# A change to a kernel

A Trainium2 kernel in raw Bass. Each change is traced through the code before it is run; then its result is given, and at the end why.

## The inputs

From the reference program:

~~~python
kernel_name = 'mk_adj_resnorm_d1_adj_r2_20b569'
_drawn_inputs = setup_inputs
def setup_inputs(seed: int=0):
    np.random.seed(seed)
    _w = jnp.asarray
    def _rec_inputs():
        import jax
        import jax.numpy as jnp
        _gk = jax.random.key(seed)
        x = 0.0002141 + 1 * jax.random.normal(jax.random.fold_in(_gk, 1), (8192, 128), jnp.float32)
        _a = jax.random.bernoulli(jax.random.fold_in(_gk, 2), 0.000976562, (8192, 8192))
        _a = jnp.logical_or(_a, jnp.swapaxes(_a, -1, -2))
        _a = jnp.logical_or(_a, jnp.eye(8192, dtype=bool))
        adj = _a.astype(jnp.int32)
        return (x, adj)
    x, adj = _rec_inputs()
    def _L0_gnn_setup():
        import jax, jax.numpy as jnp
        import numpy as np
        N, IN_DIM, OUT_DIM, K = (3072, 128, 32, 4)
        NEG_SLOPE = 0.2
        key = jax.random.key(seed)
        k1, k2, k3, k4 = jax.random.split(key, 4)
        h = jax.random.normal(k1, (N, IN_DIM), dtype=jnp.float32)
        adj = jax.random.randint(k2, (N, N), 0, 2, dtype=jnp.int32)
        W = jax.random.normal(k3, (OUT_DIM * K, IN_DIM), dtype=jnp.float32) * (1.414 / np.sqrt(IN_DIM))
        a = jax.random.normal(k4, (K, 2 * OUT_DIM), dtype=jnp.float32) * (1.414 / np.sqrt(OUT_DIM))
        return {'h': h, 'adj': adj, 'W': W, 'a': a}
    _L0_gnn_all = _L0_gnn_setup()
    _L0_gnn_in = {k: v for k, v in _L0_gnn_all.items() if k in ('W', 'a')}
    del _L0_gnn_all
    return {'x': x, 'adj': adj, 'L0_gnn_W': _L0_gnn_in['W'], 'L0_gnn_a': _L0_gnn_in['a']}
def setup_inputs(seed=0):
    import zlib
    import numpy as np
    out = dict(_drawn_inputs(seed))
    spreads = {}
    factors = {}
    for name, (base, spread) in spreads.items():
        noise = np.random.default_rng([zlib.crc32(name.encode()), seed]).standard_normal(out[name].shape)
        drawn = base * np.exp(spread * noise) if base else spread * noise
        out[name] = jnp.asarray(drawn.astype(out[name].dtype))
    for name, factor in factors.items():
        out[name] = (out[name] * factor).astype(out[name].dtype)
    return out
~~~

## The kernel

This version passes the check below.

~~~python
from contextlib import ExitStack
import concourse.bass as bass
from concourse import mybir
def gat_layernorm(nc, x, adj, W, a, out):
    fp32, bf16, fp16, i32 = mybir.dt.float32, mybir.dt.bfloat16, mybir.dt.float16, mybir.dt.int32
    u8, i8, fp8 = mybir.dt.uint8, mybir.dt.int8, mybir.dt.float8e4
    ALU = mybir.AluOpType
    ACT = mybir.ActivationFunctionType
    AX = mybir.AxisListType
    P = 128
    N, D_IN = x.shape
    HEADS, D_OUT = a.shape[0], a.shape[1] // 2
    D_ALL = HEADS * D_OUT
    SLOPE, EPS = 0.2, 1e-5
    STEEP = 2.0 ** 40
    EXPONENT_BITS = 0x7F800000
    TINY = 1e-37
    ONES = 0x01010101
    U, E = 2, 2
    IB = U * E
    ROWS = IB * P
    GROUPS = N // ROWS
    QUADS = N // ROWS
    JB = N // P
    XT = N // ROWS
    NA = 4
    N8 = 2
    NS = 4
    NL = 2
    WORDS = ROWS * IB // 4
    HC = D_OUT + 1
    BP, FP = 3, 2
    BC, FC = BP * HC, FP * HC
    CH = BC + FC
    CHUNKS = IB * HEADS
    PER_BANK = 512 // CH
    BANKS = -(-CHUNKS // PER_BANK)
    USED = PER_BANK * CH
    PC = D_ALL + 2 * HEADS
    TJ = 512 // (HEADS * HC)
    UNITS = -(-JB // TJ)
    NU = BANKS // 2
    NX = 4
    DVE_TILES = [(3, 3), (2, 3)]
    POOL_TILES = [(3, 2), (2, 2), (1, 2), (3, 1), (2, 1)]
    ACT_TILES = [(n, h) for n in range(IB) for h in range(HEADS) if (n, h) not in DVE_TILES + POOL_TILES]
    ctx = ExitStack()
    with ctx:
        def sb(name, shape, dt):
            return ctx.enter_context(nc.sbuf_tensor(name, shape, dt))
        def sem(name):
            return ctx.enter_context(nc.semaphore(name))
        G_words = sb("G", [P, JB, HEADS * BC], bf16)
        G = G_words[:, :, :].rearrange("p j (h s c) -> p j h s c", h=HEADS, s=BP)
        F = sb("F", [P, JB, HEADS, FP, HC], fp16)
        s_all = sb("s_all", [P, 2, HEADS, ROWS], fp32)
        adj_t = sb("adj_t", [P, NA, IB, ROWS], i32)
        edge = sb("edge", [P, N8, IB, ROWS], i8)
        step = sb("step", [P, NS, HEADS, WORDS], i32)
        rest = sb("rest", [P, NL, HEADS, WORDS], i32)
        xr = sb("xr", [P, 2, IB, D_IN], fp32)
        res, y = xr[:, 0], xr[:, 1]
        edge16 = edge[:, :, :, :].bitcast(bf16)
        step_u8, step_f8, rest_f8 = (
            t[:, :, :, :].bitcast(dt).rearrange("p n h (u i e) -> p n h u i e", u=U, e=E)
            for t, dt in ((step, u8), (step, fp8), (rest, fp8)))
        S_words = step[:, :, :, :].rearrange("p n h w -> p (n h w)").bitcast(fp32)
        w_sb, identf, proj = S_words[:, 0:D_IN], S_words[:, D_IN:D_IN + P], S_words[:, D_IN + P:D_IN + P + PC]
        a_blk = sb("a_blk", [P, 2 * HEADS], fp32)
        identb = sb("identb", [P, P], bf16)
        zeros = sb("zeros", [P, 2], bf16)
        a_col = sb("a_col", [P, 2], fp32)
        sd = sb("sd", [P, 2, JB, HEADS], fp32)
        d_steep, d_neg = sd[:, 0], sd[:, 1]
        x_sb = adj_t[:, :, :, :].rearrange("p n b r -> p (n b r)").bitcast(fp32).rearrange(
            "p (t b f) -> p t b f", t=XT, b=IB)
        Bv, Fv = (s_all[:, 1, h, 0:JB * HEADS].rearrange("p (j h) -> p j h", h=HEADS) for h in range(2))
        alpha = sb("alpha", [P, JB, HEADS], fp32)
        beta = sb("beta", [P, JB, HEADS], fp32)
        d_part = sb("d_part", [P, HEADS], fp32)
        d_max = sb("d_max", [P, HEADS], fp32)
        wh_part = sb("wh_part", [P, 2 * XT], fp32)
        wh_big = sb("wh_big", [P, 2], fp32)
        sigma = sb("sigma", [P, 2], fp32)
        late = sb("late", [P, CHUNKS * CH], fp32)
        xT = late[:, 0:NX * ROWS].rearrange("p (n r) -> p n r", n=NX)
        zs = late[:, 0:JB * HEADS].rearrange("p (j h) -> p j h", h=HEADS)
        left = late[:, JB * HEADS:JB * HEADS + NU * TJ * HEADS * HC].rearrange("p (n j h c) -> p n j h c", n=NU, h=HEADS, c=HC)
        s_rows = late[:, NX * ROWS:NX * ROWS + 2 * P].rearrange("p (n r) -> p n r", n=2)
        acc_sb = late[:, :].rearrange("p (k c) -> p k c", c=CH)
        rden = sb("rden", [P, IB, HEADS], fp32)
        stats = sb("stats", [P, IB, 6], fp32)
        mv = sb("mv", [P, IB, 2], fp32)
        rstd = sb("rstd", [P, IB], fp32)
        eps_t = sb("eps_t", [P, 1], fp32)
        shift = sb("shift", [P, IB], fp32)
        half_t = sb("half_t", [P, IB], fp32)
        Wh = G_words[:, :, :].bitcast(fp32)[:, :, 0:HEADS * HC].rearrange("p j (h c) -> p j h c", h=HEADS)
        bank = [ctx.enter_context(nc.psum_tensor(f"bank{n}", [P, 512], fp32)) for n in range(8)]
        acc, tr = bank[0:BANKS], bank[BANKS:8]
        wide_G, wide_F = ([acc[2 * n + k][:, 0:TJ * HEADS * HC].rearrange("p (j h c) -> p j h c", h=HEADS, c=HC)
                           for n in range(NU)] for k in range(2))
        edgeT16 = [t[:, :].bitcast(bf16).rearrange("p (u i) -> p u i", u=U) for t in tr]
        edgeT8 = [t[:, :].bitcast(i8).rearrange("p (u i e) -> p u i e", u=U, e=E) for t in tr]
        edgeT = [t[:, :].bitcast(i32).unsqueeze(1).to_broadcast([P, HEADS, WORDS]) for t in tr]
        sT = nc.dram_tensor("sT_scratch", [HEADS, N], fp32, kind="Internal").ap()
        x_v = x.rearrange("(t u p e) f -> t p u e f", u=U, p=P, e=E)
        o_v = out.rearrange("(t u p e) f -> t p u e f", u=U, p=P, e=E)
        adj_v = adj.rearrange("(g u p e) (q n) -> g q p u e n", u=U, p=P, e=E, n=ROWS)
        sT_v = sT.rearrange("h (t n) -> t h n", n=ROWS)
        sT_rows = sT.rearrange("h (n j p) -> n j h p", n=2, p=P)
        def blocks(t):
            return t.rearrange("p (u e) f -> p u e f", u=U)
        consts_set = sem("consts_set")
        w_loaded = sem("w_loaded")
        a_set = sem("a_set")
        x_loaded = [sem(f"x_loaded{n}") for n in range(XT)]
        xT_psum = sem("xT_psum")
        xT_copied = sem("xT_copied")
        wT_psum = sem("wT_psum")
        proj_set = sem("proj_set")
        wh_psum = sem("wh_psum")
        wh_copied = sem("wh_copied")
        sT_psum = sem("sT_psum")
        s_copied = sem("s_copied")
        s_stored = sem("s_stored")
        s_loaded = [sem(f"s_loaded{n}") for n in range(2)]
        d_part_set = sem("d_part_set")
        d_max_set = sem("d_max_set")
        args_set = sem("args_set")
        d_set = sem("d_set")
        exps_set = sem("exps_set")
        wide_set = sem("wide_set")
        G0_set = sem("G0_set")
        F0_set = sem("F0_set")
        left_set = sem("left_set")
        G1_set = sem("G1_set")
        G2_set = sem("G2_set")
        f_set = sem("f_set")
        adj_loaded = [sem(f"adj_loaded{n}") for n in range(NA)]
        edge_set = sem("edge_set")
        transposed = sem("transposed")
        act_compared = sem("act_compared")
        pool_compared = sem("pool_compared")
        dve_compared = sem("dve_compared")
        step_set = sem("step_set")
        rest_set = sem("rest_set")
        rest_done = sem("rest_done")
        acc_done = sem("acc_done")
        acc_act = sem("acc_act")
        res_loaded = sem("res_loaded")
        var_set = sem("var_set")
        low_set = sem("low_set")
        top_set = sem("top_set")
        rden_set = sem("rden_set")
        sum_set = sem("sum_set")
        rstd_set = sem("rstd_set")
        shift_set = sem("shift_set")
        y_set = sem("y_set")
        stored = sem("stored")
        dve_chain = sem("dve_chain")
        def chunks_of(b):
            return min(PER_BANK, CHUNKS - b * PER_BANK)
        def quad_no(g, q):
            return g * QUADS + q
        def unit(m):
            return slice(m * TJ, min(m * TJ + TJ, JB))
        def at(eng, n):
            return n if isinstance(n, int) else eng.snap(n)
        block = ctx.enter_context(nc.Block())
        LEAD = 4
        CLOSING = (2, 3, 4, 5, 6, 7, 9, 10)
        S_QUADS = (6, 8, 10, 12)
        SCALED = 15
        def done(n):
            return n + LEAD
        @block.sync
        def _(sync):
            sync.sem_inc(stored, 16 * LEAD)
            sync.dma_start(w_sb, W[:, :]).then_inc(w_loaded, 16)
            for side in range(2):
                sync.dma_start(a_col[:, side:side + 1], a[:, side * D_OUT:(side + 1) * D_OUT].rearrange("h (c o) -> h c o", o=1)
                               ).then_inc(w_loaded, 16)
            for t in range(XT):
                sync.dma_start(blocks(x_sb[:, t]), x_v[t]).then_inc(x_loaded[t], 16)
            def load_s(g, n, h):
                src = sT_v[g, h:h + 1].unsqueeze(0).to_broadcast([P, 1, ROWS])
                sync.dma_start(s_all[:, n, h:h + 1], src).then_inc(s_loaded[n], 16)
            def load_adj(g, q):
                k = quad_no(g, q)
                if k < NA:
                    sync.wait_ge(xT_psum, (k + 1) * XT // NA)
                else:
                    sync.wait_ge(edge_set, k - NA + 1)
                for u in range(U):
                    sync.dma_start(adj_t[:, q % NA, u * E:(u + 1) * E], adj_v[g, q, :, u]).then_inc(adj_loaded[q % NA], 16)
            def store_rows(g):
                sync.wait_ge(y_set, done(g + 1))
                sync.dma_start(o_v[g], blocks(y)).then_inc(stored, 16)
            def load_rows(g):
                sync.dma_start(blocks(res), x_v[g]).then_inc(res_loaded, 16)
            for g in range(GROUPS):
                for q in range(QUADS):
                    load_adj(g, q)
                    if g == 0 and q + 1 == NA:
                        for n in range(2):
                            sync.wait_ge(s_copied, n + 1)
                            sync.dma_start(sT_rows[n], s_rows[:, n]).then_inc(s_stored, 16)
                        sync.wait_ge(s_stored, 32)
                        for h in range(HEADS):
                            load_s(0, 0, h)
                    if q == 4 and g > 0:
                        if g > 1:
                            store_rows(g - 2)
                        load_rows(g - 1)
                    if q in S_QUADS and g + 1 < GROUPS:
                        if g == 0:
                            sync.wait_ge(wide_set, UNITS)
                        else:
                            sync.wait_ge(rest_done, quad_no(g, 0))
                        load_s(g + 1, (g + 1) % 2, S_QUADS.index(q))
            store_rows(GROUPS - 2)
            load_rows(GROUPS - 1)
            store_rows(GROUPS - 1)
            sync.wait_ge(stored, 16 * done(GROUPS))
        @block.gpsimd
        def _(pool):
            nc.gpsimd.memset(a_blk[:, :], 0.0)
            nc.gpsimd.memset(zeros[:, :], 0.0)
            nc.gpsimd.memset(eps_t[:, :], EPS)
            nc.gpsimd.memset(half_t[:, :], -0.5)
            nc.gpsimd.memset(Wh[:, :, :, D_OUT], 1.0)
            nc.gpsimd.memset(identb[:, :], 0.0)
            nc.gpsimd.memset(identf, 0.0).then_inc(consts_set, 1)
            pool.wait_ge(consts_set, 1)
            nc.gpsimd.affine_select(out=identb[:, :], in_=identb[:, :], compare_op=ALU.not_equal, fill=1.0,
                                    base=0, pattern=[[-1, P]], channel_multiplier=1).then_inc(consts_set, 1)
            nc.gpsimd.affine_select(out=identf, in_=identf, compare_op=ALU.not_equal, fill=1.0,
                                    base=0, pattern=[[-1, P]], channel_multiplier=1).then_inc(consts_set, 1)
            def take_edges(k):
                pool.wait_ge(adj_loaded[k % NA], 16 * U * (k // NA + 1))
                if k >= N8:
                    pool.wait_ge(transposed, k - N8 + 1)
                nc.gpsimd.tensor_scalar(edge[:, k % N8], adj_t[:, k % NA], 1.0, -1.0, ALU.min, ALU.max).then_inc(edge_set, 1)
            def close(g, part):
                top, low = acc_sb[:, :, 0:HC], acc_sb[:, :, BC:BC + HC]
                def per_row(v, width):
                    return v.rearrange("p b h -> p (b h)").unsqueeze(2).to_broadcast([P, CHUNKS, width])
                rows = slice(g * IB, (g + 1) * IB)
                if part == 0:
                    pool.wait_ge(acc_act, done((g + 2) * BANKS))
                    nc.gpsimd.tensor_tensor(low, low, acc_sb[:, :, BC + HC:CH], ALU.add).then_inc(low_set, 1)
                elif part == 1:
                    nc.gpsimd.tensor_tensor(top, top, acc_sb[:, :, HC:2 * HC], ALU.add).then_inc(top_set, 1)
                elif part == 2:
                    pool.wait_ge(low_set, 2 * g + 1)
                    nc.gpsimd.tensor_tensor(low, low, per_row(beta[:, rows, :], HC), ALU.mult).then_inc(low_set, 1)
                elif part == 3:
                    pool.wait_ge(top_set, 4 * g + 1)
                    nc.gpsimd.tensor_tensor(top, top, acc_sb[:, :, 2 * HC:BC], ALU.add).then_inc(top_set, 1)
                elif part == 4:
                    pool.wait_ge(top_set, 4 * g + 2)
                    nc.gpsimd.tensor_tensor(top, top, per_row(alpha[:, rows, :], HC), ALU.mult).then_inc(top_set, 1)
                elif part == 5:
                    pool.wait_ge(top_set, 4 * g + 3)
                    pool.wait_ge(low_set, 2 * g + 2)
                    nc.gpsimd.tensor_tensor(top, top, low, ALU.add).then_inc(top_set, 1)
                elif part == 6:
                    pool.wait_ge(rden_set, g + 1)
                    pool.wait_ge(stored, 16 * done(g))
                    nc.gpsimd.tensor_tensor(y.rearrange("p b (h c) -> p (b h) c", h=HEADS), top[:, :, 0:D_OUT],
                                            per_row(rden[:, :, :], D_OUT), ALU.mult).then_inc(sum_set, 1)
                else:
                    pool.wait_ge(sum_set, 2 * g + 1)
                    pool.wait_ge(res_loaded, 16 * g + 16)
                    nc.gpsimd.tensor_tensor(y, y, res, ALU.add).then_inc(sum_set, 1)
            def inverse_deviation(g):
                pool.wait_ge(var_set, done(g + 1))
                nc.gpsimd.tensor_tensor(rstd[:, :], mv[:, :, 1], half_t[:, :], ALU.pow).then_inc(rstd_set, 1)
            for k in range(N8):
                take_edges(k)
            pool.wait_ge(d_part_set, 1)
            nc.gpsimd.partition_all_reduce(d_max[:, :], d_part[:, :], P, bass.bass_isa.ReduceOp.max).then_inc(d_max_set, 1)
            pool.wait_ge(d_part_set, 2)
            nc.gpsimd.partition_all_reduce(wh_big[:, 1:2], wh_big[:, 0:1], P, bass.bass_isa.ReduceOp.max).then_inc(d_max_set, 1)
            for m in range(UNITS):
                pool.wait_ge(G1_set, m + 1)
                blk = unit(m)
                nc.gpsimd.tensor_tensor(G[:, blk, :, 2, :], left[:, m % NU, 0:blk.stop - blk.start], G[:, blk, :, 1, :],
                                        ALU.subtract).then_inc(G2_set, 1)
            pool.wait_ge(d_set, 1)
            for g in range(GROUPS):
                if POOL_TILES:
                    pool.wait_ge(s_loaded[g % 2], 16 * HEADS * (g // 2 + 1))
                for q in range(QUADS):
                    k = quad_no(g, q)
                    if POOL_TILES:
                        if k >= NS:
                            pool.wait_ge(rest_done, k - NS + 1)
                        for n, h in POOL_TILES:
                            last = nc.gpsimd.tensor_scalar(step_u8[:, k % NS, h, n // E, :, n % E], s_all[:, g % 2, h],
                                                           STEEP, d_steep[:, q * IB + n, h:h + 1], ALU.mult, ALU.add)
                        last.then_inc(pool_compared, 1)
                    if k + N8 < GROUPS * QUADS:
                        take_edges(k + N8)
                    if q in CLOSING and g > 0:
                        close(g - 1, CLOSING.index(q))
                    if q == 13 and g > 0:
                        inverse_deviation(g - 1)
            for part in range(len(CLOSING)):
                close(GROUPS - 1, part)
            inverse_deviation(GROUPS - 1)
        @block.scalar
        def _(act):
            act.sem_inc(acc_act, BANKS + LEAD)
            act.sem_inc(y_set, LEAD)
            act.wait_ge(consts_set, 1)
            nc.scalar.activation(sigma[:, 0:1], eps_t[:, :], ACT.Exp)
            def copy_x(t):
                act.wait_ge(xT_psum, t + 1)
                if t >= NX:
                    act.wait_ge(wh_psum, t - NX + 1)
                nc.scalar.copy(xT[:, t % NX], tr[t % 2][:, :]).then_inc(xT_copied, 1)
            for t in range(XT):
                copy_x(t)
                if t == 1:
                    act.wait_ge(wT_psum, 1)
                    nc.scalar.copy(proj, acc[BANKS - 1][:, 0:PC]).then_inc(proj_set, 1)
            act.wait_ge(args_set, 1)
            nc.scalar.activation(Fv[:, :, :], Bv[:, :, :], ACT.Exp, scale=SLOPE).then_inc(exps_set, 1)
            act.wait_ge(exps_set, 1)
            nc.scalar.activation(Bv[:, :, :], Bv[:, :, :], ACT.Exp).then_inc(exps_set, 1)
            for n in range(2):
                act.wait_ge(sT_psum, n + 1)
                nc.scalar.copy(s_rows[:, n], tr[n][:, 0:P]).then_inc(s_copied, 1)
            act.wait_ge(args_set, 2)
            nc.scalar.activation(alpha[:, :, :], alpha[:, :, :], ACT.Exp)
            nc.scalar.activation(beta[:, :, :], beta[:, :, :], ACT.Exp).then_inc(exps_set, 1)
            def second_part(m):
                act.wait_ge(left_set, m + 1)
                blk = unit(m)
                nc.scalar.copy(G[:, blk, :, 1, :], left[:, m % NU, 0:blk.stop - blk.start]).then_inc(G1_set, 1)
            for m in range(UNITS):
                act.wait_ge(wide_set, m + 1)
                blk = unit(m)
                n = blk.stop - blk.start
                nc.scalar.copy(G[:, blk, :, 0, :], wide_G[m % NU][:, 0:n]).then_inc(G0_set, 1)
                nc.scalar.copy(F[:, blk, :, 0, :], wide_F[m % NU][:, 0:n]).then_inc(F0_set, 1)
                if m > 0:
                    second_part(m - 1)
            second_part(UNITS - 1)
            def take_sums(g):
                act.wait_ge(var_set, done(g))
                for b in range(BANKS):
                    n_ch = chunks_of(b)
                    act.wait_ge(acc_done, at(act, g * BANKS + b + 1))
                    nc.scalar.copy(late[:, b * USED:b * USED + n_ch * CH], acc[b][:, 0:n_ch * CH]).then_inc(acc_act, 1)
            def normalise(g):
                act.wait_ge(shift_set, g + 1)
                for b in range(IB):
                    last = nc.scalar.activation(y[:, b], y[:, b], ACT.Identity, scale=rstd[:, b:b + 1],
                                                bias=shift[:, b:b + 1])
                last.then_inc(y_set, 1)
            def group(g, n, first=False):
                act.wait_ge(s_loaded[n], 8 * HEADS * (g + 2 - n))
                for q in range(QUADS):
                    if not first or q >= NS:
                        act.wait_ge(rest_done, at(act, quad_no(g, q) - NS + 1))
                    for b, h in ACT_TILES:
                        last = nc.scalar.activation(step_u8[:, q % NS, h, b // E, :, b % E], s_all[:, n, h], ACT.Sigmoid,
                                                    scale=STEEP, bias=d_steep[:, q * IB + b, h:h + 1])
                    last.then_inc(act_compared, 1)
                    if q == 1 and not first:
                        take_sums(g - 1)
                    if q == SCALED and not first:
                        normalise(g - 1)
            act.wait_ge(d_set, 1)
            group(0, 0, first=True)
            with act.Fori(0, GROUPS // 2 - 1) as u:
                g = 2 * u + 1
                group(g, 1)
                group(g + 1, 0)
            group(GROUPS - 1, 1)
            take_sums(GROUPS - 1)
            normalise(GROUPS - 1)
        @block.vector
        def _(dve):
            links = [0]
            def link(ins):
                links[0] += 1
                ins.then_inc(dve_chain, 1)
                return links[0]
            dve.sem_inc(var_set, LEAD)
            dve.wait_ge(consts_set, 1)
            dve.wait_ge(w_loaded, 48)
            for h in range(HEADS):
                rows = slice(h * D_OUT, (h + 1) * D_OUT)
                last = nc.vector.tensor_copy(a_blk[rows, :].rearrange("p (s h) -> p s h", s=2)[:, :, h], a_col[rows, :])
            last.then_inc(a_set, 1)
            for t in range(XT):
                dve.wait_ge(wh_psum, t + 1)
                for half in range(2):
                    src = acc[2 * (t % NU) + half][:, 0:2 * PC].rearrange("p (b c) -> p b c", b=2)
                    nc.vector.tensor_copy(Wh[:, t * IB + 2 * half:t * IB + 2 * half + 2, :, 0:D_OUT],
                                          src[:, :, 0:D_ALL].rearrange("p b (h c) -> p b h c", h=HEADS))
                    nc.vector.tensor_reduce(wh_part[:, 2 * t + half:2 * t + half + 1], src[:, :, 0:D_ALL], AX.XY,
                                            ALU.max, apply_absolute_value=True)
                    last = nc.vector.tensor_copy(sd[:, :, t * IB + 2 * half:t * IB + 2 * half + 2, :],
                                                 src[:, :, D_ALL:PC].rearrange("p b (s h) -> p s b h", s=2))
                last.then_inc(wh_copied, 1)
            dve.wait_ge(wh_copied, XT)
            s_c, d_c = sd[:, 0], sd[:, 1]
            dve.wait_ge(dve_chain, link(nc.vector.tensor_reduce(wh_big[:, 0:1], wh_part[:, :], AX.X, ALU.max)))
            nc.vector.tensor_reduce(d_part[:, :], d_c.rearrange("p j h -> p h j"), AX.X, ALU.max).then_inc(d_part_set, 1)
            nc.vector.tensor_scalar(wh_big[:, 0:1], wh_big[:, 0:1], 1.0, None, ALU.max).then_inc(d_part_set, 1)
            dve.wait_ge(d_max_set, 1)
            D_b = d_max[:, :].unsqueeze(1).to_broadcast([P, JB, HEADS])
            nc.vector.tensor_tensor(Bv[:, :, :], d_c, D_b, ALU.subtract).then_inc(args_set, 1)
            dve.wait_ge(dve_chain, link(nc.vector.tensor_tensor(alpha[:, :, :], s_c, D_b, ALU.add)))
            dve.wait_ge(dve_chain, link(nc.vector.scalar_tensor_tensor(
                beta[:, :, :], alpha[:, :, :], SLOPE, alpha[:, :, :], ALU.mult, ALU.max)))
            dve.wait_ge(dve_chain, link(nc.vector.tensor_tensor(zs, alpha[:, :, :], beta[:, :, :], ALU.subtract)))
            nc.vector.scalar_tensor_tensor(beta[:, :, :], alpha[:, :, :], SLOPE, beta[:, :, :], ALU.mult, ALU.subtract)
            dve.wait_ge(d_max_set, 2)
            dve.wait_ge(dve_chain, link(nc.vector.tensor_scalar(
                sigma[:, 0:1].bitcast(i32), wh_big[:, 1:2].bitcast(i32), EXPONENT_BITS, None, ALU.bitwise_and)))
            nc.vector.tensor_copy(alpha[:, :, :], zs).then_inc(args_set, 1)
            dve.wait_ge(dve_chain, link(nc.vector.tensor_scalar(sigma[:, 1:2], sigma[:, 0:1], 2.0 ** -14, None, ALU.mult)))
            dve.wait_ge(dve_chain, link(nc.vector.reciprocal(sigma[:, 0:1], sigma[:, 1:2])))
            dve.wait_ge(exps_set, 1)
            dve.wait_ge(dve_chain, link(nc.vector.tensor_scalar(Fv[:, :, :], Fv[:, :, :], sigma[:, 0:1], None, ALU.mult)))
            dve.wait_ge(exps_set, 2)
            def weigh(m):
                blk = unit(m)
                n = blk.stop - blk.start
                for v, to, freed in ((Bv, wide_G, G0_set), (Fv, wide_F, F0_set)):
                    if m >= NU:
                        dve.wait_ge(freed, m - NU + 1)
                        dve.wait_ge(left_set if freed is G0_set else f_set, m - NU + 1)
                    last = nc.vector.tensor_tensor(to[m % NU][:, 0:n], Wh[:, blk],
                                                   v[:, blk, :].unsqueeze(3).to_broadcast([P, n, HEADS, HC]), ALU.mult)
                last.then_inc(wide_set, 1)
            def leave(m):
                blk = unit(m)
                n = blk.stop - blk.start
                dve.wait_ge(G0_set, m + 1)
                if m >= NU:
                    dve.wait_ge(G2_set, m - NU + 1)
                nc.vector.tensor_tensor(left[:, m % NU, 0:n], wide_G[m % NU][:, 0:n], G[:, blk, :, 0, :],
                                        ALU.subtract).then_inc(left_set, 1)
                dve.wait_ge(F0_set, m + 1)
                nc.vector.tensor_tensor(F[:, blk, :, 1, :], wide_F[m % NU][:, 0:n], F[:, blk, :, 0, :],
                                        ALU.subtract).then_inc(f_set, 1)
            for m in range(UNITS):
                weigh(m)
                if m > 0:
                    leave(m - 1)
                if m == 1:
                    dve.wait_ge(sT_psum, 2)
                    dve.wait_ge(dve_chain, link(nc.vector.tensor_scalar(d_steep, d_neg, STEEP, None, ALU.mult)))
                    nc.vector.tensor_scalar(d_neg, d_neg, -1.0, None, ALU.mult).then_inc(d_set, 1)
                if m == 2:
                    dve.wait_ge(exps_set, 3)
                    nc.vector.tensor_scalar(beta[:, :, :], beta[:, :, :], sigma[:, 1:2], None, ALU.mult)
            leave(UNITS - 1)
            def compare(g, q, n):
                if q == 0:
                    dve.wait_ge(s_loaded[n], 8 * HEADS * (g + 2 - n))
                dve.wait_ge(transposed, at(dve, quad_no(g, q) + 1))
                for b, h in DVE_TILES:
                    last = nc.vector.scalar_tensor_tensor(step_u8[:, q % NS, h, b // E, :, b % E], s_all[:, n, h],
                                                          d_neg[:, q * IB + b, h:h + 1], edgeT8[q % 2][:, b // E, :, b % E],
                                                          ALU.is_ge, ALU.logical_and)
                last.then_inc(dve_compared, 1)
            def take_step(g, q):
                nth = at(dve, quad_no(g, q) + 1)
                dve.wait_ge(dve_compared, nth)
                dve.wait_ge(act_compared, nth)
                dve.wait_ge(pool_compared, nth)
                for part in ((slice(HEADS - 1, HEADS), slice(0, WORDS // U)), (slice(0, HEADS - 1), slice(0, WORDS))):
                    last = nc.vector.scalar_tensor_tensor(step[:, q % NS, part[0], part[1]], edgeT[q % 2][:, part[0], part[1]],
                                                          ONES, step[:, q % NS, part[0], part[1]],
                                                          ALU.bitwise_and, ALU.bitwise_and)
                last.then_inc(step_set, 1)
            def take_rest(g, q, waits=True):
                nth = at(dve, quad_no(g, q) + 1)
                dve.wait_ge(step_set, nth)
                if waits:
                    dve.wait_ge(rest_done, at(dve, quad_no(g, q) - NL + 1))
                nc.vector.scalar_tensor_tensor(rest[:, q % NL], step[:, q % NS], ONES, edgeT[q % 2],
                                               ALU.bitwise_xor, ALU.bitwise_and).then_inc(rest_set, 1)
            CHAIN0, CHAIN_STEP = links[0], 3
            def finish(g):
                got = [0]
                def then(ins):
                    got[0] += 1
                    ins.then_inc(dve_chain, 1)
                def wait_last():
                    dve.wait_ge(dve_chain, CHAIN0 + g * CHAIN_STEP + got[0])
                top = acc_sb[:, :, 0:HC]
                dve.wait_ge(top_set, 4 * g + 4)
                then(nc.vector.tensor_scalar(rden[:, :, :], top[:, :, D_OUT].rearrange("p (b h) -> p b h", h=HEADS),
                                             TINY, None, ALU.max))
                wait_last()
                nc.vector.reciprocal(rden[:, :, :], rden[:, :, :]).then_inc(rden_set, 1)
                for _ in range(3):
                    yield
                dve.wait_ge(sum_set, 2 * g + 2)
                for b in range(IB):
                    last = nc.vector.bn_stats(stats[:, b], y[:, b])
                then(last)
                wait_last()
                yield
                for b in range(IB):
                    last = nc.vector.bn_aggr(mv[:, b], stats[:, b])
                last.then_inc(dve_chain, 1)
                got[0] += 1
                wait_last()
                nc.vector.tensor_scalar(mv[:, :, 1], mv[:, :, 1], EPS, None, ALU.add).then_inc(var_set, 1)
                assert got[0] == CHAIN_STEP
                for _ in range(1):
                    yield
                dve.wait_ge(rstd_set, g + 1)
                nc.vector.scalar_tensor_tensor(shift[:, :], mv[:, :, 0], -1.0, rstd[:, :], ALU.mult, ALU.mult
                                               ).then_inc(shift_set, 1)
            def group(g, n, first=False, last=False):
                closing = iter(()) if first else finish(g - 1)
                for q in range(QUADS):
                    take_step(g, q)
                    if q + 1 < QUADS:
                        compare(g, q + 1, n)
                    elif not last:
                        compare(g + 1, 0, 1 - n)
                    take_rest(g, q, waits=not first or q >= NL)
                    if q >= 8:
                        next(closing, None)
                for _ in closing:
                    pass
            compare(0, 0, 0)
            group(0, 0, first=True)
            with dve.Fori(0, GROUPS // 2 - 1) as u:
                g = 2 * u + 1
                group(g, 1)
                group(g + 1, 0)
            group(GROUPS - 1, 1, last=True)
            for _ in finish(GROUPS - 1):
                pass
        @block.tensor
        def _(pe):
            pe.wait_ge(consts_set, 3)
            def transpose_x(t):
                pe.wait_ge(x_loaded[t], 16)
                if t > 1:
                    pe.wait_ge(xT_copied, t - 1)
                for b in range(IB):
                    last = nc.tensor.transpose(tr[t % 2][:, b * P:(b + 1) * P], x_sb[:, t, b], identf)
                last.then_inc(xT_psum, 1)
            def project(t):
                pe.wait_ge(xT_copied, t + 1)
                if t >= NU:
                    pe.wait_ge(wh_copied, t - NU + 1)
                for b in range(IB):
                    last = nc.tensor.matmul(acc[2 * (t % NU) + b // 2][:, (b % 2) * PC:(b % 2 + 1) * PC],
                                            xT[:, t % NX, b * P:(b + 1) * P], proj, start=True, stop=True)
                last.then_inc(wh_psum, 1)
            transpose_x(0)
            transpose_x(1)
            pe.wait_ge(a_set, 1)
            pe.wait_ge(w_loaded, 48)
            nc.tensor.transpose(acc[BANKS - 1][:, 0:P], w_sb, identf)
            nc.tensor.matmul(acc[BANKS - 1][:, P:PC], w_sb, a_blk[:, :], start=True, stop=True).then_inc(wT_psum, 1)
            pe.wait_ge(proj_set, 1)
            for t in range(XT):
                project(t)
                if t + 2 < XT:
                    transpose_x(t + 2)
            pe.wait_ge(wh_copied, XT)
            pe.wait_ge(xT_copied, XT)
            for n in range(2):
                nc.tensor.transpose(tr[n][:, 0:P], sd[:, 0, n * JB // 2:(n + 1) * JB // 2, :].rearrange("p j h -> p (j h)"), identf
                                    ).then_inc(sT_psum, 1)
            def transpose_edges(q):
                for u in range(U):
                    for b in range(IB):
                        last = nc.tensor.transpose(edgeT16[q % 2][:, u, b * P:(b + 1) * P],
                                                   edge16[:, q % N8, b, u * P:(u + 1) * P], identb[:, :])
                last.then_inc(transposed, 1)
            def add_quad(q, matrix, values, width, first, before=None, after=None):
                for k in range(BANKS):
                    if before is not None:
                        before(k)
                    for c in range(k * PER_BANK, k * PER_BANK + chunks_of(k)):
                        b, h = c // HEADS, c % HEADS
                        col = c % PER_BANK * CH + first
                        for n in range(IB):
                            last = nc.tensor.matmul(acc[k][:, col:col + width],
                                                    matrix[:, h, n // E, b * P:(b + 1) * P, n % E],
                                                    values[:, q * IB + n, h].rearrange("p s c -> p (s c)"),
                                                    start=False, stop=False, skip_group_check=True)
                    if after is not None:
                        after(k)
                return last
            def open_bank(g, k):
                pe.wait_ge(acc_act, done(g * BANKS + k + 1))
                nc.tensor.matmul(acc[k][:, USED:USED + 2], identb[:, :], zeros[:, :], start=True, stop=False,
                                 skip_group_check=True)
            def close_bank(k):
                nc.tensor.matmul(acc[k][:, USED:USED + 2], identb[:, :], zeros[:, :], start=False, stop=True,
                                 skip_group_check=True).then_inc(acc_done, 1)
            def group(g):
                for q in range(QUADS):
                    k = quad_no(g, q)
                    pe.wait_ge(step_set, k + 1)
                    add_quad(q, step_f8[:, q % NS], G, BC, 0, before=(lambda b: open_bank(g, b)) if q == 0 else None)
                    pe.wait_ge(rest_set, k + 1)
                    if k + 2 < GROUPS * QUADS:
                        pe.wait_ge(edge_set, k + 3)
                        transpose_edges(q + 2)
                    add_quad(q, rest_f8[:, q % NL], F, FC, BC, after=close_bank if q + 1 == QUADS else None
                             ).then_inc(rest_done, 1)
            pe.wait_ge(s_copied, 2)
            for k in range(2):
                pe.wait_ge(edge_set, k + 1)
                transpose_edges(k)
            pe.wait_ge(G2_set, UNITS)
            pe.wait_ge(f_set, UNITS)
            for g in range(GROUPS):
                group(g)
_INS = ["x", "adj", "L0_gnn_W", "L0_gnn_a"]
def kernel(**inputs):
    import numpy as np
    import concourse.bacc as bacc
    from concourse.bass_utils import run_bass_kernel_spmd
    nc = bacc.Bacc("TRN2", target_bir_lowering=False, num_devices=1)
    arrays, args = {}, []
    for name in _INS:
        v = np.ascontiguousarray(inputs[name])
        arrays[f"in_{name}"] = v
        args.append(nc.dram_tensor(f"in_{name}", v.shape, mybir.dt.from_np(v.dtype), kind="ExternalInput").ap())
    shape = inputs["x"].shape
    args.append(nc.dram_tensor("out", shape, mybir.dt.float32, kind="ExternalOutput").ap())
    gat_layernorm(nc, *args)
    r = run_bass_kernel_spmd(nc, [arrays], core_ids=[0])
    return r.results[0]["out"]
~~~

## The check

Each version is built for the chip and then run in the instruction-level simulator with its race detector on. The run must end, and the outputs must be finite and agree with the reference within bounds. A version can fail by a data race, a semaphore race, a deadlock, NaN or inf, wrong values, a read of memory that it has not written, or a refusal by the build. The simulator fills memory that was never written with NaN and refuses most reads of bytes that still belong to an earlier tile.

## Change 1, to the kernel above

~~~diff
--- before.py
+++ after.py
@@ -87,7 +87,7 @@
         zs = late[:, 0:JB * HEADS].rearrange("p (j h) -> p j h", h=HEADS)
         left = late[:, JB * HEADS:JB * HEADS + NU * TJ * HEADS * HC].rearrange("p (n j h c) -> p n j h c", n=NU, h=HEADS, c=HC)
         s_rows = late[:, NX * ROWS:NX * ROWS + 2 * P].rearrange("p (n r) -> p n r", n=2)
-        acc_sb = late[:, :].rearrange("p (k c) -> p k c", c=CH)
+        top_sums, low_sums = (late[:, n * CHUNKS * HC:(n + 1) * CHUNKS * HC].rearrange("p (k c) -> p k c", c=HC) for n in range(2))
         rden = sb("rden", [P, IB, HEADS], fp32)
         stats = sb("stats", [P, IB, 6], fp32)
         mv = sb("mv", [P, IB, 2], fp32)
@@ -147,7 +147,7 @@
         rest_set = sem("rest_set")
         rest_done = sem("rest_done")
         acc_done = sem("acc_done")
-        acc_act = sem("acc_act")
+        acc_taken = sem("acc_taken")
         res_loaded = sem("res_loaded")
         var_set = sem("var_set")
         low_set = sem("low_set")
@@ -169,7 +169,7 @@
             return n if isinstance(n, int) else eng.snap(n)
         block = ctx.enter_context(nc.Block())
         LEAD = 4
-        CLOSING = (2, 3, 4, 5, 6, 7, 9, 10)
+        CLOSING = (2, 3, 4, 6, 7)
         S_QUADS = (6, 8, 10, 12)
         SCALED = 15
         def done(n):
@@ -243,29 +243,20 @@
                     pool.wait_ge(transposed, k - N8 + 1)
                 nc.gpsimd.tensor_scalar(edge[:, k % N8], adj_t[:, k % NA], 1.0, -1.0, ALU.min, ALU.max).then_inc(edge_set, 1)
             def close(g, part):
-                top, low = acc_sb[:, :, 0:HC], acc_sb[:, :, BC:BC + HC]
+                top, low = top_sums, low_sums
                 def per_row(v, width):
                     return v.rearrange("p b h -> p (b h)").unsqueeze(2).to_broadcast([P, CHUNKS, width])
                 rows = slice(g * IB, (g + 1) * IB)
                 if part == 0:
-                    pool.wait_ge(acc_act, done((g + 2) * BANKS))
-                    nc.gpsimd.tensor_tensor(low, low, acc_sb[:, :, BC + HC:CH], ALU.add).then_inc(low_set, 1)
+                    pool.wait_ge(acc_taken, done((g + 2) * BANKS))
+                    nc.gpsimd.tensor_tensor(low, low, per_row(beta[:, rows, :], HC), ALU.mult).then_inc(low_set, 1)
                 elif part == 1:
-                    nc.gpsimd.tensor_tensor(top, top, acc_sb[:, :, HC:2 * HC], ALU.add).then_inc(top_set, 1)
+                    nc.gpsimd.tensor_tensor(top, top, per_row(alpha[:, rows, :], HC), ALU.mult).then_inc(top_set, 1)
                 elif part == 2:
-                    pool.wait_ge(low_set, 2 * g + 1)
-                    nc.gpsimd.tensor_tensor(low, low, per_row(beta[:, rows, :], HC), ALU.mult).then_inc(low_set, 1)
+                    pool.wait_ge(top_set, 2 * g + 1)
+                    pool.wait_ge(low_set, g + 1)
+                    nc.gpsimd.tensor_tensor(top, top, low, ALU.add).then_inc(top_set, 1)
                 elif part == 3:
-                    pool.wait_ge(top_set, 4 * g + 1)
-                    nc.gpsimd.tensor_tensor(top, top, acc_sb[:, :, 2 * HC:BC], ALU.add).then_inc(top_set, 1)
-                elif part == 4:
-                    pool.wait_ge(top_set, 4 * g + 2)
-                    nc.gpsimd.tensor_tensor(top, top, per_row(alpha[:, rows, :], HC), ALU.mult).then_inc(top_set, 1)
-                elif part == 5:
-                    pool.wait_ge(top_set, 4 * g + 3)
-                    pool.wait_ge(low_set, 2 * g + 2)
-                    nc.gpsimd.tensor_tensor(top, top, low, ALU.add).then_inc(top_set, 1)
-                elif part == 6:
                     pool.wait_ge(rden_set, g + 1)
                     pool.wait_ge(stored, 16 * done(g))
                     nc.gpsimd.tensor_tensor(y.rearrange("p b (h c) -> p (b h) c", h=HEADS), top[:, :, 0:D_OUT],
@@ -312,7 +303,6 @@
             inverse_deviation(GROUPS - 1)
         @block.scalar
         def _(act):
-            act.sem_inc(acc_act, BANKS + LEAD)
             act.sem_inc(y_set, LEAD)
             act.wait_ge(consts_set, 1)
             nc.scalar.activation(sigma[:, 0:1], eps_t[:, :], ACT.Exp)
@@ -349,12 +339,6 @@
                 if m > 0:
                     second_part(m - 1)
             second_part(UNITS - 1)
-            def take_sums(g):
-                act.wait_ge(var_set, done(g))
-                for b in range(BANKS):
-                    n_ch = chunks_of(b)
-                    act.wait_ge(acc_done, at(act, g * BANKS + b + 1))
-                    nc.scalar.copy(late[:, b * USED:b * USED + n_ch * CH], acc[b][:, 0:n_ch * CH]).then_inc(acc_act, 1)
             def normalise(g):
                 act.wait_ge(shift_set, g + 1)
                 for b in range(IB):
@@ -370,8 +354,6 @@
                         last = nc.scalar.activation(step_u8[:, q % NS, h, b // E, :, b % E], s_all[:, n, h], ACT.Sigmoid,
                                                     scale=STEEP, bias=d_steep[:, q * IB + b, h:h + 1])
                     last.then_inc(act_compared, 1)
-                    if q == 1 and not first:
-                        take_sums(g - 1)
                     if q == SCALED and not first:
                         normalise(g - 1)
             act.wait_ge(d_set, 1)
@@ -381,7 +363,6 @@
                 group(g, 1)
                 group(g + 1, 0)
             group(GROUPS - 1, 1)
-            take_sums(GROUPS - 1)
             normalise(GROUPS - 1)
         @block.vector
         def _(dve):
@@ -391,6 +372,7 @@
                 ins.then_inc(dve_chain, 1)
                 return links[0]
             dve.sem_inc(var_set, LEAD)
+            dve.sem_inc(acc_taken, BANKS + LEAD)
             dve.wait_ge(consts_set, 1)
             dve.wait_ge(w_loaded, 48)
             for h in range(HEADS):
@@ -489,6 +471,15 @@
                     dve.wait_ge(rest_done, at(dve, quad_no(g, q) - NL + 1))
                 nc.vector.scalar_tensor_tensor(rest[:, q % NL], step[:, q % NS], ONES, edgeT[q % 2],
                                                ALU.bitwise_xor, ALU.bitwise_and).then_inc(rest_set, 1)
+            def take_sums(g):
+                for b in range(BANKS):
+                    n_ch = chunks_of(b)
+                    sums = acc[b][:, 0:n_ch * CH].rearrange("p (k c) -> p k c", c=CH)
+                    top, low = (t[:, b * PER_BANK:b * PER_BANK + n_ch] for t in (top_sums, low_sums))
+                    dve.wait_ge(acc_done, at(dve, g * BANKS + b + 1))
+                    for to, part in ((top, sums[:, :, 0:BC]), (low, sums[:, :, BC:CH])):
+                        last = nc.vector.tensor_reduce(to, part.rearrange("p k (s c) -> p k c s", c=HC), AX.X, ALU.add)
+                    last.then_inc(acc_taken, 1)
             CHAIN0, CHAIN_STEP = links[0], 3
             def finish(g):
                 got = [0]
@@ -497,9 +488,8 @@
                     ins.then_inc(dve_chain, 1)
                 def wait_last():
                     dve.wait_ge(dve_chain, CHAIN0 + g * CHAIN_STEP + got[0])
-                top = acc_sb[:, :, 0:HC]
-                dve.wait_ge(top_set, 4 * g + 4)
-                then(nc.vector.tensor_scalar(rden[:, :, :], top[:, :, D_OUT].rearrange("p (b h) -> p b h", h=HEADS),
+                dve.wait_ge(top_set, 2 * g + 2)
+                then(nc.vector.tensor_scalar(rden[:, :, :], top_sums[:, :, D_OUT].rearrange("p (b h) -> p b h", h=HEADS),
                                              TINY, None, ALU.max))
                 wait_last()
                 nc.vector.reciprocal(rden[:, :, :], rden[:, :, :]).then_inc(rden_set, 1)
@@ -527,6 +517,8 @@
                 closing = iter(()) if first else finish(g - 1)
                 for q in range(QUADS):
                     take_step(g, q)
+                    if q == 0 and not first:
+                        take_sums(g - 1)
                     if q + 1 < QUADS:
                         compare(g, q + 1, n)
                     elif not last:
@@ -543,6 +535,7 @@
                 group(g, 1)
                 group(g + 1, 0)
             group(GROUPS - 1, 1, last=True)
+            take_sums(GROUPS - 1)
             for _ in finish(GROUPS - 1):
                 pass
         @block.tensor
@@ -601,7 +594,7 @@
                         after(k)
                 return last
             def open_bank(g, k):
-                pe.wait_ge(acc_act, done(g * BANKS + k + 1))
+                pe.wait_ge(acc_taken, done(g * BANKS + k + 1))
                 nc.tensor.matmul(acc[k][:, USED:USED + 2], identb[:, :], zeros[:, :], start=True, stop=False,
                                  skip_group_check=True)
             def close_bank(k):
~~~

### Trace

1. The hunks in order, with N=8192, HC=33, BC=99, FC=66, CH=165, CHUNKS=16, PER_BANK=3, BANKS=6, USED=495, GROUPS=QUADS=16, JB=64.
 - `acc_sb` becomes `top_sums` (floats 0..527 of `late`) and `low_sums` (528..1055).
 - Semaphore `acc_act` is renamed `acc_taken`.
 - `CLOSING` goes from `(2, 3, 4, 5, 6, 7, 9, 10)` to `(2, 3, 4, 6, 7)`.
 - Pool `close` goes from eight parts to five, with new counts on `low_set` and `top_set`.
 - ScalarE loses the initial `acc_act` increment, `take_sums` with its `var_set` wait, and both calls.
 - VectorE gains the initial `acc_taken` increment, a `take_sums` made of `tensor_reduce`, a call at q == 0 and a call before the last `finish`.
 - `finish` waits on `2 * g + 2` and reads `top_sums`.
 - PE `open_bank` waits on `acc_taken`.

2. Operands of the new reduce. `sums` is [128, n_ch, 165] of one bank, with n_ch = 3 for banks 0..4 and 1 for bank 5. `part.rearrange("p k (s c) -> p k c s", c=HC)` gives [128, 3, 33, 3] for the top and [128, 3, 33, 2] for the low part. That is a partition dimension and three free ones, reduced over the innermost; the output is [128, 3, 33]. The Trainium skill's PSUM page allows VectorE one tensor input from PSUM, and the output is fp32 in SBUF. The slice `b * PER_BANK:b * PER_BANK + n_ch` ends at 16 for b=5, inside the 16 chunks. The s blocks are the parts of G (99 = 3*33) and of F (66 = 2*33), so the sums equal those of the removed additions. No illegal operand appears.

3. Aliases in `late`. Do `top_sums` or `low_sums` land on live data at the first `take_sums(0)`? Floats 0..1055 overlap `xT`, `zs` (0..255) and `left` (256..1443). The last readers of `left` are the Pool subtractions that increment `G2_set`. PE runs `pe.wait_ge(G2_set, UNITS)` before group 0, and DVE waits on `acc_done` from PE. `xT` was read by PE before `wh_psum`, on which DVE waited. `zs` was read by DVE itself, ahead of `exps_set` 3, on which DVE waited too. These close.

4. Rewrites in later groups. `take_sums(g-1)` overwrites the sums of g-2. Their last reader is the Pool multiplication into `y`, the first `sum_set` increment for g-2. `finish(g-2)` waits `sum_set, 2 * g + 2` by its own g and is drained within group g-1. DVE thus passes that wait before it overwrites, and the removed `var_set` wait on ScalarE has no memory left to guard. For `shift`: `finish(g+1)` writes it after `sum_set` of g+1. That follows `stored` for g, which follows `y_set` of g, given by the ACT readers. That is ordered as well.

5. Counts of `acc_taken`. Start 10. PE `open_bank(0, 5)` needs 0+5+1+4 = 10: met. `open_bank(1, 0)` needs 11, given by bank 0 of `take_sums(0)`. Pool `close(0, 0)` needs done(12) = 16 = 10+6: met after `take_sums(0)`. The last, `close(15, 0)`, needs 17*6+4 = 106 = 10+96: met.

6. Does `take_sums(0)` at q=0 of group 1 block itself? It follows `take_step(1,0)` and waits `acc_done` 1..6, from `close_bank` in PE quad 15. That quad needs `rest_set` 16, issued by `take_rest(0,15)` before, and `edge_set` 18, issued by Pool iteration k=15 through `take_edges(17)`. `compare(1,1)` needs `transposed` 18, made in PE quad 15 ahead of its second `add_quad`. PE at quad 16 holds `step_set` 17 and waits only on `acc_taken`. No cycle here.

7. Counts of the five parts, first closing g=0. Part 0 (q=2): `low_set` 1. Part 1 (q=3): `top_set` 1. Part 2 (q=4): waits `top_set` 1 and `low_set` 1, gives `top_set` 2. `finish(0)` waits `top_set` 2. Part 3 waits `rden_set` 1 and `stored` 64, which is the initial lead. Part 4 waits `sum_set` 1 and `res_loaded` 16. The numbers match; what remains is when each waiter sits relative to its setter.

8. Where is `rden_set` given? In `finish(0)`, a generator, before its first `yield`. It is advanced only by
 `if q >= 8: next(closing, None)`
 after `take_step(g, q)`, `compare` and `take_rest` of that quad. The diff leaves this line alone: its position lies between the hunks at 527 and 543. So `rden_set` 1 comes from DVE at group 1, q=8, at the earliest.

9. Where does Pool wait for it? `close(g - 1, CLOSING.index(q))` with index 3 is now at q=6, where it was q=9 for the old part 6. In group 1, Pool iteration k=22 (q=6) issues its compares, bringing `pool_compared` to 23, runs `take_edges(24)`, then meets `pool.wait_ge(rden_set, 1)`. Pool's later compares for k=23 and k=24 stand behind this wait in its one instruction stream.

10. Can DVE reach q=8 of group 1 meanwhile? `take_step(1, 7)` has nth = 16+7+1 = 24 and does `dve.wait_ge(pool_compared, nth)`. `POOL_TILES` has five entries, and `last.then_inc(pool_compared, 1)` in the Pool block is the only increment. The count is 23 and Pool is parked at `rden_set`. DVE waits on Pool, Pool on DVE, on every schedule.

11. Could `finish(0)` run elsewhere? The loop `for _ in closing` comes after quad 15, later still. The old placement, part 6 at q=9, had `pool_compared` at 26 before the wait, against the 25 that `take_step(1,8)` asks, so it was free of the cycle. The new q=6 reverses the order by two quads.

12. The rest stops as a consequence: PE lacks `step_set` 24, `rest_done` ends at 23, ACT stalls on `rest_done` after its slots fill, and sync stalls on `edge_set`. Nothing is stored for row group 0, since `y` is never written.

13. Weighing: operands, aliases and semaphore totals are consistent, and no race or bad value was found up to group 1, quad 6. The certain fault is the cycle of `rden_set` against `pool_compared`, met first in group 1. The forecast is a deadlock.

Verdict before the run: it deadlocks (chance of passing: 2 in 100).

### Result

The version deadlocked.

~~~text
DeadlockException: Deadlock detected!
simulate(): machine quiescent with 51 timeline(s) still parked — deadlock:
  core 0 I-1299: parked on SemWait { wait: SyncWait { sync_type: semaphore, id: 160, ant_name: Some("rden_set"), wait_mode: sem_ge_imm, wait_value: Some(1), wait_reg: None }, receive_overhead_ns: 8 }
  core 0 I-186: parked on SemWait { wait: SyncWait { sync_type: semaphore, id: 146, ant_name: Some("edge_set"), wait_mode: sem_ge_imm, wait_value: Some(26), wait_reg: None }, receive_overhead_ns: 0 }
  core 0 I-4100: parked on SemWait { wait: SyncWait { sync_type: semaphore, id: 153, ant_name: Some("rest_done"), wait_mode: sem_ge_reg, wait_value: None, wait_reg: Some("Activation_tmp_4097") }, receive_overhead_ns: 8 }
  core 0 I-5238: parked on SemWait { wait: SyncWait { sync_type: semaphore, id: 149, ant_name: Some("pool_compared"), wait_mode: sem_ge_reg, wait_value: None, wait_reg: Some("DVE_tmp_5227") }, receive_overhead_ns: 7 }
[cut]
~~~

## Trying a fix

Steps 8 to 10 found this fault: I-1299 is parked on `rden_set` for 1, and I-5238 on `pool_compared`, its value held in a register. The `CLOSING` line set it off; index 3 must again come after the compare that VectorE's q == 8 needs.

~~~diff
--- before.py
+++ after.py
@@ -170,5 +170,5 @@
         block = ctx.enter_context(nc.Block())
         LEAD = 4
-        CLOSING = (2, 3, 4, 6, 7)
+        CLOSING = (2, 3, 4, 9, 10)
         S_QUADS = (6, 8, 10, 12)
         SCALED = 15
~~~

At q == 9 Pool has issued the compares that `take_step(g, 8)` needs, so `finish` can give `rden_set`; part 4 at q == 10 precedes VectorE's `sum_set` wait at q == 11. The three early parts still give `top_set` before q == 8, and the counts of `acc_taken`, `low_set` and `top_set` are untouched. The risk is a race of the new reductions hidden behind the deadlock; the waits on `sum_set` and `acc_done` appear to cover them. Chance of passing: 91 in 100.

The patched version passed the check.

The run confirms that the deadlock is gone and the outputs agree; the patched version was not run on a chip. The patch cures the fault and adds no wait. It gives up the earlier trips for parts 3 and 4, which stand again at q == 9 and q == 10, and keeps the reductions on VectorE. The later Pool wait on VectorE's closing work needs no move: `inverse_deviation` at q == 13 comes after `var_set` at q == 12.

## Why change 1 failed

The rule comes from the code: each engine's stream takes its waits in order, so two engines stop for good when the increment that each waits for stands behind the other's wait. The passing kernel had the same `if q >= 8` line and was protected by the old part 6 standing at q == 9, behind the compares of that quad. A chip would hang as well.

The trace in hindsight. The forecast was right, and steps 8 to 10 decided it. Recounted, step 11's 26 against 25 for the old placement also holds, and step 12's account of the stalls of sync and ScalarE fits the message. The patched version keeps the new `take_sums`, its `tensor_reduce` operands and the `acc_taken` counts, so the simulator accepts what steps 2 to 6 closed; that settles nothing about the chip.

To carry over. When parts of one engine's work are moved to earlier loop trips, find for each wait the trip in which the other engine gives the increment, and check that this engine has by then issued every increment the other needs to reach that trip.
